# Splitting the remaining x load and first layer norm into two parts spread over the attention loop, with one score matmul group issued earlier

A Trainium2 kernel in raw Bass, reviewed for correctness before it was run.

## The reference

~~~python
import numpy as np
import jax
import jax.numpy as jnp
def _softmax(x, axis=-1):
    return jax.nn.softmax(x, axis=axis)
def _gelu(x):
    return jax.nn.gelu(x, approximate=True)
def _silu(x):
    return jax.nn.silu(x)
def _sigmoid(x):
    return jax.nn.sigmoid(x)
def _layernorm(x, axis=-1, eps=1e-05):
    m = jnp.mean(x, axis=axis, keepdims=True)
    v = jnp.var(x, axis=axis, keepdims=True)
    return (x - m) / jnp.sqrt(v + eps)
def _scatter_add(tgt, idx, src, axis=0):
    return tgt.at[idx].add(src)
def _segment_sum(src, seg, n):
    return jax.ops.segment_sum(src, seg, n)
kernel_name = 'mk_flamingo_gated_d1_seqx_r4_a8939d'
def setup_inputs(seed: int=0):
    np.random.seed(seed)
    _w = jnp.asarray
    def _rec_inputs():
        import jax
        import jax.numpy as jnp
        _rk = jax.random.key(seed)
        x = 7.22e-05 + 1 * jax.random.normal(jax.random.fold_in(_rk, 1), (16, 128, 256), jnp.float32)
        _lenS = 128 - jax.random.randint(jax.random.fold_in(_rk, 7), (16,), 0, max(1, 128 // 4) + 1, jnp.int32)
        _lenS2 = 128 - jax.random.randint(jax.random.fold_in(_rk, 8), (16,), 0, max(1, 128 // 4) + 1, jnp.int32)
        _ctx_768P = jax.random.normal(jax.random.fold_in(_rk, 11), (16, 16, 192), jnp.float32)
        _ctx_768c = jax.random.dirichlet(jax.random.fold_in(_rk, 511), 0.3 * jnp.ones((16,), jnp.float32), (16, 128))
        _ctx_768t = jnp.einsum('bsk,bkd->bsd', _ctx_768c, _ctx_768P)
        _ctx_768t = _ctx_768t * jax.lax.rsqrt(jnp.mean(jnp.square(_ctx_768t)) + 1e-12) * 0.953939
        ctx_768 = 2.09791e-05 + 1.00001 * (_ctx_768t + 0.3 * jax.random.normal(jax.random.fold_in(_rk, 611), (16, 128, 192), jnp.float32))
        _validS = jnp.arange(128)[None, :] < _lenS[:, None]
        _validS2 = jnp.arange(128)[None, :] < _lenS2[:, None]
        _causal = jnp.tril(jnp.ones((128, 128), dtype=bool))
        mask_BxS_bk0 = jnp.logical_not(jnp.broadcast_to(_validS[:, :], (16, 128)))
        _g = jax.random.normal(jax.random.fold_in(_rk, 9001), (2, 1), jnp.float32)
        _g = jnp.sign(_g) * jnp.maximum(jnp.abs(_g), 1.0) + (_g == 0) * 1.0
        g_xattn = _g[0]
        g_ffn = _g[1]
        return (x, ctx_768, mask_BxS_bk0, g_xattn, g_ffn)
    x, ctx_768, mask_BxS_bk0, g_xattn, g_ffn = _rec_inputs()
    def _L0_xattn_setup():
        import jax, jax.numpy as jnp
        import numpy as np
        NUM_HEADS = 16
        key = jax.random.key(seed)
        k1, k2, k3, k4, k5 = jax.random.split(key, 5)
        B, N, C = (4, 512, 256)
        N2, Cy = (256, 192)
        x = jax.random.normal(k1, (B, N, C), dtype=jnp.float32)
        y = jax.random.normal(k2, (B, N2, Cy), dtype=jnp.float32)
        pad_mask = jax.random.randint(k3, (B, N), 0, 2).astype(jnp.bool_)
        Wq = jax.random.normal(k4, (C, C), dtype=jnp.float32) * C ** (-0.5)
        Wkv = jax.random.normal(k5, (2 * C, Cy), dtype=jnp.float32) * Cy ** (-0.5)
        return {'x': x, 'y': y, 'pad_mask': pad_mask, 'Wq': Wq, 'Wkv': Wkv}
    _L0_xattn_all = _L0_xattn_setup()
    _L0_xattn_in = {k: v for k, v in _L0_xattn_all.items() if k in ('Wq', 'Wkv')}
    del _L0_xattn_all
    def _L0_ffn_setup():
        import jax, jax.numpy as jnp
        import numpy as np
        E = 8
        TOPK = 2
        H = 256
        I = 256
        ISH = I * 2
        B, S = (2, 256)
        key = jax.random.key(seed)
        ks = jax.random.split(key, 7)
        s = 0.02
        return {'hidden_states': jax.random.normal(ks[0], (B, S, H), jnp.float32), 'w_router': jax.random.normal(ks[1], (H, E), jnp.float32) * s, 'fc1_w': jax.random.normal(ks[2], (E, H, 2 * I), jnp.float32) * s, 'fc2_w': jax.random.normal(ks[3], (E, I, H), jnp.float32) * s, 'gate_w': jax.random.normal(ks[4], (H, ISH), jnp.float32) * s, 'up_w': jax.random.normal(ks[5], (H, ISH), jnp.float32) * s, 'down_w': jax.random.normal(ks[6], (ISH, H), jnp.float32) * s}
    _L0_ffn_all = _L0_ffn_setup()
    _L0_ffn_in = {k: v for k, v in _L0_ffn_all.items() if k in ('w_router', 'fc1_w', 'fc2_w', 'gate_w', 'up_w', 'down_w')}
    del _L0_ffn_all
    return {'x': x, 'ctx_768': ctx_768, 'mask_BxS_bk0': mask_BxS_bk0, 'g_xattn': g_xattn, 'g_ffn': g_ffn, 'L0_xattn_Wq': _L0_xattn_in['Wq'], 'L0_xattn_Wkv': _L0_xattn_in['Wkv'], 'L0_ffn_w_router': _L0_ffn_in['w_router'], 'L0_ffn_fc1_w': _L0_ffn_in['fc1_w'], 'L0_ffn_fc2_w': _L0_ffn_in['fc2_w'], 'L0_ffn_gate_w': _L0_ffn_in['gate_w'], 'L0_ffn_up_w': _L0_ffn_in['up_w'], 'L0_ffn_down_w': _L0_ffn_in['down_w']}
def reference(x, ctx_768, mask_BxS_bk0, g_xattn, g_ffn, L0_xattn_Wq, L0_xattn_Wkv, L0_ffn_w_router, L0_ffn_fc1_w, L0_ffn_fc2_w, L0_ffn_gate_w, L0_ffn_up_w, L0_ffn_down_w):
    import jax
    import jax.numpy as jnp
    def _L0_xattn_ref(x, y, pad_mask, Wq, Wkv):
        import jax, jax.numpy as jnp
        import numpy as np
        NUM_HEADS = 16
        B, N, C = x.shape
        N2 = y.shape[1]
        H = NUM_HEADS
        d = C // H
        scale = d ** (-0.5)
        q = (x @ Wq.T).reshape(B, N, H, d).transpose(0, 2, 1, 3)
        kv = (y @ Wkv.T).reshape(B, N2, 2, H, d).transpose(2, 0, 3, 1, 4)
        k, v = (kv[0], kv[1])
        attn = jnp.einsum('bhnd,bhmd->bhnm', q * scale, k)
        attn = jnp.where(pad_mask[:, None, :, None], attn, jnp.float32(-1000000000.0))
        attn = jax.nn.softmax(attn, axis=-1)
        out = jnp.einsum('bhnm,bhmd->bhnd', attn, v)
        return out.transpose(0, 2, 1, 3).reshape(B, N, C)
    def _L0_ffn_ref(hidden_states, w_router, fc1_w, fc2_w, gate_w, up_w, down_w):
        import jax, jax.numpy as jnp
        import numpy as np
        E = 8
        TOPK = 2
        H = 256
        I = 256
        ISH = I * 2
        B, S = (2, 256)
        orig_shape = hidden_states.shape
        x = hidden_states.reshape(-1, orig_shape[-1])
        logits = x @ w_router
        top_logits, top_idx = jax.lax.top_k(logits, TOPK)
        scores = jax.nn.softmax(top_logits, axis=-1)
        flat_idx = top_idx.reshape(-1)
        sorted_idx = jnp.argsort(flat_idx)
        permuted = x[sorted_idx // TOPK]
        eid = flat_idx[sorted_idx]
        out_perm = jnp.zeros((permuted.shape[0], orig_shape[-1]), x.dtype)
        for e in range(E):
            m = (eid == e).astype(x.dtype)[:, None]
            h1 = permuted * m @ fc1_w[e]
            proj, gate = jnp.split(h1, 2, axis=-1)
            out_perm = out_perm + jax.nn.silu(proj) * gate @ fc2_w[e]
        unperm = jnp.zeros_like(out_perm).at[sorted_idx].set(out_perm)
        moe_out = (unperm.reshape(-1, TOPK, orig_shape[-1]) * scores[:, :, None]).sum(axis=1)
        moe_out = moe_out.reshape(orig_shape)
        shared = jax.nn.silu(hidden_states @ gate_w) * (hidden_states @ up_w) @ down_w
        return moe_out + shared
    x = x + jnp.tanh(g_xattn[0]) * _L0_xattn_ref(_layernorm(x, axis=-1), ctx_768, mask_BxS_bk0, L0_xattn_Wq, L0_xattn_Wkv)
    x = x + jnp.tanh(g_ffn[0]) * _L0_ffn_ref(_layernorm(x, axis=-1), L0_ffn_w_router, L0_ffn_fc1_w, L0_ffn_fc2_w, L0_ffn_gate_w, L0_ffn_up_w, L0_ffn_down_w)
    return x
_drawn_inputs = setup_inputs
def setup_inputs(seed=0):
    import zlib
    import numpy as np
    out = dict(_drawn_inputs(seed))
    spreads = {}
    factors = {'L0_ffn_w_router': 6.186,
     'L0_ffn_fc1_w': 5.336,
     'L0_ffn_fc2_w': 5.33,
     'L0_ffn_gate_w': 2.735,
     'L0_ffn_up_w': 2.711,
     'L0_ffn_down_w': 2.695}
    for name, (base, spread) in spreads.items():
        noise = np.random.default_rng([zlib.crc32(name.encode()), seed]).standard_normal(out[name].shape)
        drawn = base * np.exp(spread * noise) if base else spread * noise
        out[name] = jnp.asarray(drawn.astype(out[name].dtype))
    for name, factor in factors.items():
        out[name] = (out[name] * factor).astype(out[name].dtype)
    return out
~~~

## The kernel before

This version passed the check below.

Parts that the change does not touch are left out, as marked.

~~~python
from contextlib import ExitStack
import numpy as np
import concourse.bass as bass
from concourse import mybir
ALU = mybir.AluOpType
ACT = mybir.ActivationFunctionType
F32 = mybir.dt.float32
F32R = mybir.dt.float32r
BF16 = mybir.dt.bfloat16
I32 = mybir.dt.int32
U32 = mybir.dt.uint32
U8 = mybir.dt.uint8
AX_X = mybir.AxisListType.X
P = 128
HEADS = 16
HD = 16
PIECES = 6
VW = 32
NV = 8
K_ROWS = [(0, 0), (0, 1), (0, 2), (1, 3), (1, 4), (2, 5)]
Q_ROWS = [(0, 0), (0, 3), (0, 5), (1, 1), (1, 4), (2, 2)]
TURN = 8
CLAMPED = "the tables are clamped to this range on the chip"
HEAD = 5
EPS = 1e-5
TWO_ONES = float(np.array([0x3F803F80], np.uint32).view(np.float32)[0])
# ... lines 27 to 36 left out
def build_program(nc, x, ctx_t, mask, gates, wq, wk, wv, w_router, fc1, fc2, gate_w, up_w, down_w, out):
    T, D = x.shape
    B = T // P
    G = B // 2
    TG = 2 * P
    KC = ctx_t.shape[0]
    E = w_router.shape[2]
    FI = fc1.shape[2] // 2
    ISH = gate_w.shape[2]
    R = T + P
    NULL_ROW = E * R
    NT = (2 * T + E * (P - 1)) // P
    NW = -(-NT // 8)
    ROW = D + 2
    CH = 4
    NCH = B // CH
    NJ = ISH // P
    xs = nc.dram_tensor("dispatched", (NULL_ROW + P, ROW), F32, kind="Internal").ap()
    ys = nc.dram_tensor("expert_rows", (2 * T, D), F32, kind="Internal").ap()
    x_view = x.rearrange("(b p) d -> p b d", p=P)
    out_view = out.rearrange("(b p) d -> p b d", p=P)
    y_view = ys.rearrange("(p b k) d -> p b k d", p=P, k=2)
    with ExitStack() as es:
        start = {}
        def sb(name, shape, dt=F32):
            start[name] = (nc.sbuf_base + 31) // 32 * 32
            return es.enter_context(nc.sbuf_tensor(name, shape, dt))
        def over(name, place, shape, words=0):
            return nc.alloc_sbuf_tensor_at(name, shape, F32R, offset=start[place] + 4 * words)
        def sem(name):
            return es.enter_context(nc.semaphore(name))
# ... lines 68 to 81 left out
        down_s = sb("down_s", [P, NJ, D])
        x_all = sb("x_all", [P, B, D])
        xt_all = sb("xt_all", [P, 2, T])
        ctx_s = sb("ctx_s", [KC, 2, 2, TG])
# ... lines 86 to 186 left out
        act = nc.alloc_sbuf_tensor_at("act", [P, 2, FI], F32, offset=start["row_s"] + 4 * (o0 + 4 * P + 2 * FI))
        o0 += 4 * P + 4 * FI
        act_hi, act_lo = over("act_hi", "row_s", [P, 2, 2, P], o0), over("act_lo", "sig_0", [P, 2, 2, P], 4 * P)
        assert start["row_s"] + 4 * (o0 + 4 * P) <= start["past"] + 4 * 8 * NT
        row_6 = nc.alloc_sbuf_tensor_at("row_6", [P, 4, ROW], F32, offset=start["ctx_s"])
        row_7 = nc.alloc_sbuf_tensor_at("row_7", [P, 4, ROW], F32, offset=start["ctx_s"] + 4 * 4 * ROW)
        row_h = nc.alloc_sbuf_tensor_at("row_h", [P, 2, 4, ROW], F32, offset=start["hid_0"])
        rows_of = ([row_s[:, 0], row_s[:, 1], row_h[:, 0], row_h[:, 1], row_s[:, 0], row_s[:, 1]]
                   + [row_6[:, :, :], row_7[:, :, :]])
        units = [(0, 1), (2, 3), (4, 5), (6,), (7,)]
        ended = {unit[-1]: u for u, unit in enumerate(units)}
        rows_in_unit = [home[:, :, :, :].rearrange("p g m c -> p (g m) c") for home in (row_s, row_h, row_s)
                        ] + [row_6[:, :, :], row_7[:, :, :]]
        ALL_0, ALL_1 = 64 * (G - 2), 64 * 2 + 16
        y_out = v_s[:, :, :, :].rearrange("p a b c -> p (a b c)")[:, 0:4 * D].rearrange("p (r c) -> p r c", r=4)
        dst_u = slot_u[:, 0, :]
        ps = es.enter_context(nc.psum_tensor("ps", [P, 8, 512], F32))
        ps_s = ps[:, 0:2, :].rearrange("p b (h t) -> p (b h) t", h=4)
        ps_t = ps[:, 2:4, :].rearrange("p b (h t) -> p (b h) t", h=4)
        ps_o = ps[:, 4, :]
        ps_kq = ps[:, 5, :]
        ps_q0 = ps[:, 2, :]
        ps_v = ps[:, 6, :]
        ps_c = ps[:, 7, :]
        ps_x = ps_c.rearrange("p (k t) -> p k t", k=2)
        ps_m = ps_c[0:3 * HEADS, 256:256 + P // 2].bitcast(BF16)
        sums_0 = [ps[:, 5 + t // 2, D * (t % 2):D * (t % 2) + D] for t in range(CH)]
        sums = [ps[:, 4 + t, 0:D] for t in range(CH)]
        names = """x_in0 x_in1 x_rest ctx_in0 ctx_in1 wq_in wk_in wv_in kones_ok small_in wr_in ffn_in fc1_in fc2_in
            const_ok tanh_ok gates_done zero_row_ok v_ones_ok wr_ok
            ln1_var rs1_ok nm_ok xn_ok xnt_done xnt_ok k_done q_done v_done v_ok
            k1_ok k2_ok k3_ok q1_ok q2_ok q3_ok kr_ok qr_ok qst0 qst1 kst0 kst1
            s_done00 s_done01 s_done10 s_done11 max_ok00 max_ok01 max_ok10 max_ok11 pieces_ok0 pieces_ok1
            maxt_done0 maxt_done1 maxt_ok0 maxt_ok1 rows_in0 rows_in1
            st_done00 st_done01 st_done10 st_done11 probs_ok00 probs_ok01 probs_ok10 probs_ok11
            pv_done00 pv_done01 pv_done10 pv_done11 ot_ok0 ot_ok1 ot_done0 ot_done1 o_read0 o_read1
            ln2_var0 ln2_var1 rs2_ok0 rs2_ok1 xn2_ok0 xn2_ok1 dup_ok0 dup_ok1
            x2t_done xt_ok router_done lg_read dif_ok ex_ok oh_ok w_ok pos_done pos_read slots_ok cum_ok
            scat0 scat1 table_ok words_ok pads_ok pad_out dve_link pool_link
            gu0_done hid0_ok gu_done sil_ok hid_ok down_done base_ok
            tile_in0 tile_in1 tile_in2 tile_in3 xst_done xst_ok h_done silm_ok act_ok actt_done actt_ok y_done y_ok
            dst_ok ysc0 ysc1 ysc2 ysc3 y_in0 y_in1 y_in2 y_in3 y_half y_added sig_ok out_done
            fhi_ok flo_ok high_ok low_ok xlo_ok prod_ok hhi_ok f2hi_ok f2lo_ok ahi_ok""".split()
        S = {n: sem(n) for n in names}
        def four(name):
            return [[S[f"{name}{j}{h}"] for h in range(2)] for j in range(2)]
        def two(name):
            return [S[f"{name}{j}"] for j in range(2)]
        x_in0, x_in1, x_rest = S["x_in0"], S["x_in1"], S["x_rest"]
        wq_in, wk_in, wv_in, kones_ok = S["wq_in"], S["wk_in"], S["wv_in"], S["kones_ok"]
        small_in, wr_in, ffn_in, fc1_in, fc2_in = S["small_in"], S["wr_in"], S["ffn_in"], S["fc1_in"], S["fc2_in"]
        const_ok, tanh_ok, gates_done, zero_row_ok = S["const_ok"], S["tanh_ok"], S["gates_done"], S["zero_row_ok"]
        v_ones_ok, wr_ok, ln1_var, rs1_ok = S["v_ones_ok"], S["wr_ok"], S["ln1_var"], S["rs1_ok"]
        xn_ok, xnt_done, xnt_ok = S["xn_ok"], S["xnt_done"], S["xnt_ok"]
        k_done, q_done, v_done, v_ok = S["k_done"], S["q_done"], S["v_done"], S["v_ok"]
        k_ok, q_ok = [S["k1_ok"], S["k2_ok"], S["k3_ok"]], [S["q1_ok"], S["q2_ok"], S["q3_ok"]]
        kr_ok, qr_ok, nm_ok = S["kr_ok"], S["qr_ok"], S["nm_ok"]
        gu0_done, hid0_ok = S["gu0_done"], S["hid0_ok"]
        ctx_in, qst, kst, rows_in, scat = two("ctx_in"), two("qst"), two("kst"), two("rows_in"), two("scat")
        s_done, max_ok, st_done, probs_ok, pv_done = (four("s_done"), four("max_ok"), four("st_done"),
                                                      four("probs_ok"), four("pv_done"))
        pieces_ok, maxt_done, maxt_ok = two("pieces_ok"), two("maxt_done"), two("maxt_ok")
        ot_ok, ot_done, o_read, ln2_var = two("ot_ok"), two("ot_done"), two("o_read"), two("ln2_var")
        rs2_ok, xn2_ok, dup_ok = two("rs2_ok"), two("xn2_ok"), two("dup_ok")
        x2t_done, xt_ok, router_done, lg_read = S["x2t_done"], S["xt_ok"], S["router_done"], S["lg_read"]
        dif_ok, ex_ok, oh_ok, w_ok = S["dif_ok"], S["ex_ok"], S["oh_ok"], S["w_ok"]
        pos_done, pos_read, slots_ok, cum_ok = S["pos_done"], S["pos_read"], S["slots_ok"], S["cum_ok"]
        table_ok, words_ok, pad_out = S["table_ok"], S["words_ok"], S["pad_out"]
        pads_ok = S["pads_ok"]
        dve_link, pool_link = S["dve_link"], S["pool_link"]
        gu_done, sil_ok, hid_ok, down_done, base_ok = (S["gu_done"], S["sil_ok"], S["hid_ok"], S["down_done"],
                                                       S["base_ok"])
        tile_in = [S[f"tile_in{r}"] for r in range(4)]
        ysc = [S[f"ysc{r}"] for r in range(4)]
        y_got, y_half = [S[f"y_in{c}"] for c in range(4)], S["y_half"]
        xst_done, xst_ok, h_done, silm_ok, act_ok = (S["xst_done"], S["xst_ok"], S["h_done"], S["silm_ok"],
                                                     S["act_ok"])
# ... lines 264 to 287 left out
        def _(sp):
            sp.dma_start(x_all[:, 0:2, :], x_view[:, 0:2, :]).then_inc(x_in0, 16)
            def load_ctx(g):
                if g >= 2:
# ... lines 292 to 298 left out
                            sp.wait_ge(st_done[j][h], g - 1)
            def stack_k(g, piece):
                sp.wait_ge(k_ok[piece], g + 1)
                for p, row in K_ROWS:
                    if p == piece:
                        sp.dma_start(k_st[row:PIECES * HD:PIECES, g % 2].rearrange("p h t -> p (h t)"),
                                     k_pc[:, p, :]).then_inc(kst[g % 2], 16)
            def stack_q(g, piece):
                sp.wait_ge(q_ok[piece], g + 1)
                for p, row in Q_ROWS:
                    if p == piece:
                        sp.dma_start(q_st[row:PIECES * HD:PIECES, g % 2].rearrange("p h t -> p (h t)"),
                                     q_pc[:, p, :]).then_inc(qst[g % 2], 16)
            def max_rows(g, j):
                sp.wait_ge(maxt_ok[j], g + 1)
                if g >= 2:
                    sp.wait_ge(st_done[j][0], g - 1)
                    sp.wait_ge(st_done[j][1], g - 1)
                sp.dma_start(q_st[PIECES * HD:PIECES * HD + 3, g % 2, :, P * j:P * j + P],
                             mx_t[:, j, :]).then_inc(rows_in[j], 16)
            load_ctx(0)
            sp.dma_start(mask_u[:, :], mask).then_inc(small_in, 16)
            sp.dma_start(gate_r[:, :], gates).then_inc(small_in, 16)
            sp.dma_start(wv_s[:, :, :], wv).then_inc(wv_in, 16)
            sp.dma_start(x_all[:, 2:4, :], x_view[:, 2:4, :]).then_inc(x_in1, 16)
            load_ctx(1)
            sp.wait_ge(wr_ok, 1)
            sp.dma_start(wr_s[:, :, 0:E], w_router).then_inc(wr_in, 16)
            sp.dma_start(x_all[:, 4:B, :], x_view[:, 4:B, :]).then_inc(x_rest, 16)
            stack_k(0, 0)
            stack_k(0, 1)
            stack_k(0, 2)
            stack_q(0, 1)
            stack_q(0, 2)
            for s in range(2, G + 3):
                if live(s - 3):
                    max_rows(s - 3, 0)
                if live(s - 2) and s > 2:
                    stack_q(s - 2, 0)
                    stack_q(s - 2, 1)
                    stack_q(s - 2, 2)
                if live(s - 3):
                    max_rows(s - 3, 1)
                if live(s):
                    load_ctx(s)
                if live(s - 1):
                    stack_free(s - 1)
                    stack_k(s - 1, 0)
                    stack_k(s - 1, 1)
                    stack_k(s - 1, 2)
            sp.wait_ge(zero_row_ok, 1)
            sp.wait_ge(pads_ok, 1)
            pads = nc.values_load_multi_w_load_instructions(
                pad_i[0:1, :], engines=[mybir.EngineType.SP], min_val=0, max_val=NULL_ROW - P)[1]
            for e in range(E):
                sp.dma_start(xs[bass.ds(pads[e], P), :], zrow[:, :]).then_inc(pad_out, 16)
            sp.wait_ge(table_ok, 1)
            first = nc.values_load_multi_w_load_instructions(
                base_i[0:1, 0:HEAD], engines=[mybir.EngineType.SP], min_val=0, max_val=NULL_ROW,
                    skip_runtime_bounds_check_because=CLAMPED)[1]
            sp.wait_ge(scat[0], ALL_0)
            sp.wait_ge(scat[1], ALL_1)
            sp.wait_ge(pad_out, 16 * E)
# ... lines 362 to 377 left out
            for c in range(NCH - 1):
                sp.wait_ge(y_added, c + 1)
                sp.wait_ge(base_ok, CH * (c + 1))
                sp.dma_start(out_view[:, CH * c:CH * c + CH, :], x_all[:, CH * c:CH * c + CH, :]).then_inc(out_done, 16)
            for t in range(0, CH, 2):
                sp.wait_ge(base_ok, B - CH + t + 1)
                sp.dma_start(out_view[:, B - CH + t, :], x_all[:, B - CH + t, :]).then_inc(out_done, 16)
            sp.wait_ge(out_done, 16 * (NCH - 1 + CH))
        @block.gpsimd
        def _(pool):
# ... lines 388 to 410 left out
            nc.gpsimd.dma_start(xs[NULL_ROW:NULL_ROW + P, :], zrow[:, :]).then_inc(scat[1], 16)
            def power1(b0, b1, count):
                pool.wait_ge(ln1_var, count)
                nc.gpsimd.tensor_tensor(rs1[:, b0:b1], ve1[:, b0:b1], mhalf[:, b0:b1], ALU.pow).then_inc(rs1_ok, 1)
# ... lines 415 to 417 left out
                                        ALU.pow).then_inc(rs2_ok[j], 1)
            def dispatch(g):
                u = g // 2 if g < 6 else g - 3
                if g == units[u][0]:
                    pool.wait_ge(slots_ok, u + 1)
                    pool.wait_ge(w_ok, u + 1)
                    pool.wait_ge(dup_ok[0], units[u][-1] + 1)
                    pool.wait_ge(dup_ok[1], units[u][-1] + 1)
                for m in range(4):
                    if (g, m) == (G - 4, 1):
                        power2(G - 1, 0)
                    if (g, m) == (G - 3, 0):
                        power2(G - 1, 1)
                    nc.gpsimd.indirect_dma_start(
                        xs, bass.IndirectOffsetOnAxis(slot_u[:, g, m:m + 1], 0), rows_of[g][:, m, :], None,
                        bounds_check=NULL_ROW + P - 1, oob_is_err=False).then_inc(scat[u == 1], 16)
            def third(g, taken, rest, second, out, ready):
                pool.wait_ge(second, g + 1)
                if g:
                    pool.wait_ge(taken[(g - 1) % 2], 96 * ((g - 1) // 2 + 1))
                nc.gpsimd.tensor_tensor(out[:, 2, :], rest, out[:, 1, :], ALU.subtract).then_inc(ready, 1)
            power1(0, 2, 1)
            power1(2, 4, 2)
            pool.wait_ge(rs1_ok, 2)
            nc.gpsimd.memset(k_f[PIECES * HD:PIECES * HD + 3, :], TWO_ONES).then_inc(kones_ok, 1)
            pool.wait_ge(kones_ok, 1)
            third(0, kst, k_rest, k_ok[1], k_pc, k_ok[2])
            third(0, qst, q_rest, q_ok[1], q_pc, q_ok[2])
            power1(4, B, 3)
            third(1, kst, k_rest, k_ok[1], k_pc, k_ok[2])
            third(1, qst, q_rest, q_ok[1], q_pc, q_ok[2])
            for s in range(2, G + 2):
                if live(s - 3):
                    power2(s - 3, 0)
                if live(s - 6):
                    dispatch(s - 6)
                if live(s - 3):
                    power2(s - 3, 1)
                if live(s):
                    third(s, kst, k_rest, k_ok[1], k_pc, k_ok[2])
                    third(s, qst, q_rest, q_ok[1], q_pc, q_ok[2])
            dispatch(G - 4)
            dispatch(G - 3)
            dispatch(G - 2)
            dispatch(G - 1)
            def low_half(low, w, high):
                nc.gpsimd.tensor_tensor(low, w, high.bitcast(F32), ALU.subtract).then_inc(low_ok, 1)
            def scatter(t):
                r = t.c % 4
                tiles = held(pool, t.n(1))
                pool.wait_ge(pool_link, 5)
                pool.wait_ge(y_ok, tiles)
                pool.wait_ge(dst_ok, tiles)
                nc.gpsimd.indirect_dma_start(
                    ys, bass.IndirectOffsetOnAxis(dst_u[:, r:r + 1], 0), y_out[:, r, :], None,
                    bounds_check=2 * T - 1, oob_is_err=False).then_inc(ysc[r], 16)
                if isinstance(t.i, int) and t.c in (1, 3):
                    c = 2 + t.c // 2
                    tokens = slice(CH * P * c, CH * P * (c + 1))
                    pool.wait_ge(high_ok, c + 2)
                    low_half(xt_lo[:, :, tokens], xt_all[:, :, tokens], xt_hi[:, 2 * c - 4:2 * c - 2, :])
            for n, (low, w, high) in enumerate(((gate_lo, gate_s, gate_hi), (up_lo, up_s, up_hi),
                                                (down_lo, down_s, down_hi))):
                pool.wait_ge(gu_done, NJ)
                pool.wait_ge(f2lo_ok, E)
                if n == 2:
                    pool.wait_ge(down_done, 2 * CH)
                pool.wait_ge(high_ok, n + 1)
                low_half(low[:, :, :], w[:, :, :], high[:, :, :])
            expert_steps(pool, scatter)
        @block.scalar
        def _(sa):
            sa.dma_start(wk_s[:, :, :, :], wk).then_inc(wk_in, 16)
            sa.dma_start(wq_s[:, :, :, :], wq).then_inc(wq_in, 16)
            def load_experts(e):
                sa.dma_start(fc1_s[:, 2 * e:2 * e + 2, :], fc1[:, 2 * e:2 * e + 2, :]).then_inc(fc1_in, 16)
                sa.dma_start(fc2_s[:, 2 * e:2 * e + 2, :], fc2[:, 2 * e:2 * e + 2, :]).then_inc(fc2_in, 16)
            def norm1(g):
                sa.wait_ge(nm_ok, min(g + 1, 3))
                if g:
                    sa.wait_ge(xnt_done, g)
                for j in range(2):
                    b = 2 * g + j
                    nc.scalar.activation(xn[:, j, :], x_all[:, b, :], ACT.Identity, bias=nm1[:, b:b + 1],
                                         scale=rm1[:, b:b + 1]).then_inc(xn_ok, 1)
            def first(g, done, taken, out, ready, whole=ps_kq):
                sa.wait_ge(done, g + 1)
                if g:
                    sa.wait_ge(taken[(g - 1) % 2], 96 * ((g - 1) // 2 + 1))
                nc.scalar.activation(out[:, 0, :], whole, ACT.Copy).then_inc(ready, 1)
            def second(g, rest_ok, rest, out, ready):
                sa.wait_ge(rest_ok, g + 1)
                nc.scalar.activation(out[:, 1, :], rest, ACT.Copy).then_inc(ready, 1)
            def normed_t(g):
                sa.wait_ge(xnt_done, g + 1)
                if g:
                    sa.wait_ge(q_done, g)
                nc.scalar.activation(xn_t[:, :, :], ps_v.rearrange("p (k t) -> p k t", k=2),
                                     ACT.Copy).then_inc(xnt_ok, 1)
            def values_in(g):
                sa.wait_ge(v_done, g + 1)
                if g == 0:
                    sa.wait_ge(v_ones_ok, 1)
                    sa.wait_ge(tanh_ok, 1)
                if g >= 2:
                    sa.wait_ge(pv_done[0][1], g - 1)
                    sa.wait_ge(pv_done[1][1], g - 1)
# ... lines 525 to 558 left out
            def high_of_fc1(e):
                sa.wait_ge(fc1_in, 16 * E)
                nc.scalar.activation(fc1_hi[:, 2 * e:2 * e + 2, :], fc1_s[:, 2 * e:2 * e + 2, :],
                                     ACT.Copy).then_inc(fhi_ok, 1)
# ... lines 563 to 588 left out
            for s in range(2, G + 2):
# ... lines 590 to 625 left out
                if s in (2, 3, 4):
                    to, of = ((gate_s, gate_w), (up_s, up_w), (down_s, down_w))[s - 2]
                    sa.dma_start(to[:, :, :], of).then_inc(ffn_in, 16)
            def high_of_fc2(e):
                sa.wait_ge(fc2_in, 16 * E)
                nc.scalar.activation(fc2_hi[:, 2 * e:2 * e + 2, :], fc2_s[:, 2 * e:2 * e + 2, :],
                                     ACT.Copy).then_inc(f2hi_ok, 1)
# ... lines 633 to 732 left out
            for t in range(1, CH, 2):
                sa.wait_ge(base_ok, B - CH + t + 1)
                sa.dma_start(out_view[:, B - CH + t, :], x_all[:, B - CH + t, :]).then_inc(out_done, 16)
        @block.vector
        def _(ve):
# ... lines 738 to 749 left out
            nc.vector.memset(cum[:, :], 0.0).then_inc(cum_ok, 1)
            def stats(b0, b1):
                for b in range(b0, b1):
                    nc.vector.bn_stats(st1[:, b, :], x_all[:, b, :]).then_inc(dve_link, 1)
                links[0] += b1 - b0
                ve.wait_ge(dve_link, links[0])
# ... lines 756 to 759 left out
                nc.vector.tensor_scalar(ve1[:, b0:b1], mv1[:, b0:b1, 1], EPS, None, ALU.add).then_inc(ln1_var, 1)
            def first_norm(b0, b1, count):
                ve.wait_ge(rs1_ok, count)
                link(nc.vector.tensor_tensor(rm1[:, b0:b1], rs1[:, b0:b1], mask_f[:, b0:b1], ALU.mult))
                nc.vector.scalar_tensor_tensor(nm1[:, b0:b1], mv1[:, b0:b1, 0], -1.0, rm1[:, b0:b1],
                                               ALU.mult, ALU.mult).then_inc(nm_ok, 1)
            def gated(j):
                ve.wait_ge(sig_ok, j + 1)
# ... lines 768 to 804 left out
            def residual(g, j):
                ve.wait_ge(o_read[j], g + 1)
                xb = x_all[:, 2 * g + j, :]
                link(nc.vector.tensor_tensor(xb, xb, atts[j], ALU.add))
                link(nc.vector.bn_stats(st2[:, :], xb))
# ... lines 810 to 812 left out
            def norm2(g, j):
# ... lines 814 to 817 left out
                elif 4 <= g < G - 2:
                    ve.wait_ge(scat[0], 64 * 2)
                nc.vector.tensor_scalar(rows_of[g][:, 2 * j, 0:D], x_all[:, 2 * g + j, :], mv2[:, g % 2, j, 0:1],
                                        rs2[:, g % 2, j:j + 1], ALU.subtract, ALU.mult).then_inc(xn2_ok[j], 1)
            def logits(g):
# ... lines 823 to 871 left out
                    return
                u, n = ended[g], 2 * len(units[ended[g]])
                ve.wait_ge(ex_ok, u + 1)
                link(nc.vector.tensor_scalar(den[:, 0:n, :], ex[:, 0:n, :], 1.0, None, ALU.add))
                link(nc.vector.reciprocal(sc1[:, 0:n, :], den[:, 0:n, :]))
                rows = rows_in_unit[u].rearrange("p (j k) c -> p j k c", k=2)
                link(nc.vector.tensor_scalar(rows[:, :, 0, D + 1:D + 2], sc1[:, 0:n, :], tg[:, 1:2], None, ALU.mult))
                nc.vector.tensor_tensor(rows[:, :, 1, D + 1:D + 2], rows[:, :, 0, D + 1:D + 2], ex[:, 0:n, :],
                                        ALU.mult).then_inc(dve_link, 1)
                links[0] += 1
                half = 4 * (u == len(units) - 1)
                nc.vector.tensor_copy(rows_in_unit[u][:, :, D], dest_f[:, half:half + 2 * n]).then_inc(w_ok, 1)
                ve.wait_ge(w_ok, u + 1)
                if n == 4:
                    link(nc.vector.tensor_scalar(dest_f[:, :], dest_f[:, :], -8.0, None, ALU.add))
            link(nc.vector.memset(v_s[:, :, :, :], 0.0))
            ones = v_s[:, :, :, :].rearrange("p a j (h e) -> p (a j h) e", e=VW)[:, :, HD:HD + 1]
            nc.vector.memset(ones, 1.0).then_inc(v_ones_ok, 1)
            ve.wait_ge(x_in0, 16)
            stats(0, 2)
            ve.wait_ge(small_in, 32)
            link(nc.vector.tensor_copy(mask_f[:, :], mask_u[:, :].bitcast(U8)))
            first_norm(0, 2, 1)
            ve.wait_ge(x_in1, 16)
            stats(2, 4)
            first_norm(2, 4, 2)
            rest(0, ps_kq, k_ok[0], k_pc, k_ok[2], k_rest, kr_ok)
            rest(0, ps_q0, q_ok[0], q_pc, q_ok[2], q_rest, qr_ok)
            ve.wait_ge(x_rest, 16)
            stats(4, B)
            rest(1, ps_kq, k_ok[0], k_pc, k_ok[2], k_rest, kr_ok)
            first_norm(4, B, 3)
            ve.wait_ge(const_ok, 11)
            nc.vector.tensor_copy(e_f[:, :], e_i[:, :]).then_inc(dve_link, 1)
            nc.vector.tensor_copy(t_f[:, :], t_i[:, :]).then_inc(dve_link, 1)
            links[0] += 2
            link(nc.vector.tensor_copy(dest_f[:, :], dest_i[:, :]))
            link(nc.vector.tensor_scalar(er_f[:, :], e_f[:, :], float(R), None, ALU.mult))
            relink()
            for s in range(2, G + 2):
                if live(s - 2):
                    maxima(s - 2, 0, 0)
                if live(s - 5):
                    places(s - 5)
                if live(s - 4):
                    norm2(s - 4, 0)
                    norm2(s - 4, 1)
                if live(s - 2):
                    maxima(s - 2, 0, 1)
                if live(s - 3):
                    attended(s - 3, 0)
                if live(s - 2):
                    pieces(s - 2, 0)
                if live(s - 3):
                    residual(s - 3, 0)
                if live(s - 2):
                    maxima(s - 2, 1, 0)
                if live(s - 1):
                    rest(s - 1, ps_kq, q_ok[0], q_pc, q_ok[2], q_rest, qr_ok)
                if live(s - 5):
                    weights(s - 5)
                if live(s - 2):
                    maxima(s - 2, 1, 1)
                if live(s - 4):
                    logits(s - 4)
                if live(s - 2):
                    pieces(s - 2, 1)
                if live(s - 4):
                    choice(s - 4)
                    chosen(s - 4)
                if live(s - 3):
                    attended(s - 3, 1)
                if live(s):
                    rest(s, ps_kq, k_ok[0], k_pc, k_ok[2], k_rest, kr_ok)
                if live(s - 3):
                    residual(s - 3, 1)
                relink()
            def sum_and_add(c, at, banks):
                for t in range(CH):
                    ve.wait_ge(down_done, c * CH + t + 1 if c >= 1 else (t | 1) + 1)
                    xb = x_all[:, at + t, :] if isinstance(at, int) else x_all[:, bass.ds(at + t, 1), :].rearrange(
                        "p a d -> p (a d)")
                    nc.vector.scalar_tensor_tensor(xb, banks[t], tg[:, 1:2], xb, ALU.mult, ALU.add
                                                   ).then_inc(base_ok, 1)
            def times(c, j):
                ve.wait_ge(sil_ok, j + 1)
                nc.vector.tensor_tensor(hid_1[:, j, :], ps[:, BANKS_1[j % 2][1], :], sil_sh[:, j % 2], ALU.mult
                                        ).then_inc(hid_ok, 1)
            def low_of_fc1(e):
                ve.wait_ge(fhi_ok, e + 1)
                nc.vector.tensor_tensor(fc1_lo[:, 2 * e:2 * e + 2, :], fc1_s[:, 2 * e:2 * e + 2, :],
                                        fc1_hi[:, 2 * e:2 * e + 2, :].bitcast(F32), ALU.subtract).then_inc(flo_ok, 1)
            def low_of_fc2(e):
                ve.wait_ge(f2hi_ok, e + 1)
                nc.vector.tensor_tensor(fc2_lo[:, 2 * e:2 * e + 2, :], fc2_s[:, 2 * e:2 * e + 2, :],
                                        fc2_hi[:, 2 * e:2 * e + 2, :].bitcast(F32), ALU.subtract).then_inc(f2lo_ok, 1)
            def table():
                ve.wait_ge(pos_done, len(units))
                link(nc.vector.tensor_copy(c_f[:, :], ps_c[0:1, 224:232]))
                nc.vector.tensor_tensor(pad_f[:, :], er_f[0:1, :], c_f[:, :], ALU.add).then_inc(dve_link, 1)
                links[0] += 1
                link(nc.vector.tensor_scalar(c_up[:, :], c_f[:, :], float(P - 1), None, ALU.add))
                nc.vector.tensor_copy(pad_i[:, :], pad_f[:, :]).then_inc(pads_ok, 1)
                link(nc.vector.tensor_scalar(c_sh[:, :], c_up[:, :], 7, None, ALU.logical_shift_right))
                link(nc.vector.tensor_copy(nt_f[:, :], c_sh[:, :]))
# ... lines 977 to 990 left out
                link(nc.vector.scalar_tensor_tensor(base_f[:, :], t_f[:, :], float(P), base_f[:, :], ALU.mult, ALU.add))
                nc.vector.tensor_scalar(base_i[:, :], base_f[:, :], float(NULL_ROW), None, ALU.min).then_inc(table_ok, 1)
                link(nc.vector.tensor_scalar(eid_i[:, 0:NT], eid_f[:, :], float(E - 1), None, ALU.min))
                link(nc.vector.tensor_tensor(eid_s[:, :], eid_i[:, :], bits[:, :], ALU.logical_shift_left))
                link(nc.vector.reduce_sum(word_f[:, :], eid_s[:, :].rearrange("o (w r) -> o w r", r=8), AX_X))
# ... lines 996 to 1093 left out
            def add_expert(c, k):
                xc = x_all[:, CH * c:CH * c + CH, :]
                if k == 0:
                    ve.wait_ge(y_got[c], 16)
# ... lines 1098 to 1127 left out
        def _(pe):
# ... lines 1129 to 1141 left out
            def keys(g):
                if g == 0:
                    pe.wait_ge(wk_in, 16)
                elif g == 1:
                    pe.wait_ge(kr_ok, 1)
# ... lines 1147 to 1154 left out
            def queries(g):
                pe.wait_ge(xnt_ok, g + 1)
                if g == 0:
                    pe.wait_ge(wq_in, 16)
                else:
                    pe.wait_ge(kr_ok, g + 1)
# ... lines 1161 to 1176 left out
            def values_proj(g):
                if g == 0:
                    pe.wait_ge(wv_in, 16)
                pe.wait_ge(xnt_ok, g + 1)
                for j in range(2):
# ... lines 1182 to 1184 left out
                last.then_inc(v_done, 1)
            def scores(g, j, h):
                if (j, h) == (0, 0):
                    pe.wait_ge(qst[g % 2], 96 * (g // 2 + 1))
# ... lines 1189 to 1213 left out
            def scores_t(g, j, h):
                if h == 0:
# ... lines 1216 to 1220 left out
                    else:
                        pe.wait_ge(kones_ok, 1)
                else:
                    pe.wait_ge(probs_ok[j][0], g + 1)
# ... lines 1225 to 1250 left out
            def tokens_t(g):
                pe.wait_ge(xn2_ok[0], g + 1)
                pe.wait_ge(xn2_ok[1], g + 1)
                pe.wait_ge(maxt_ok[1], min(g + 2, G))
                if g:
                    pe.wait_ge(lg_read, g)
# ... lines 1257 to 1263 left out
            def router(g):
                if g == 0:
                    pe.wait_ge(wr_in, 16)
                pe.wait_ge(xt_ok, g + 1)
                pe.wait_ge(maxt_ok[0], min(g + 3, G))
                for j in range(2):
                    for k in range(2):
# ... lines 1271 to 1274 left out
            def positions(g):
# ... lines 1276 to 1279 left out
                pe.wait_ge(cum_ok, u + 1)
                pe.wait_ge(maxt_ok[1], min(g + 3, G))
                for j in range(n):
                    at = ps_c[:, 192 + 8 * j:200 + 8 * j]
# ... lines 1284 to 1296 left out
            def gate_0(j):
                if j == 0:
                    pe.wait_ge(ffn_in, 48)
                    pe.wait_ge(xt_ok, 2)
                    pe.wait_ge(v_ok, G)
# ... lines 1302 to 1308 left out
                                     xt_all[:, k, 0:CH * P], start=k == 0, stop=k == 1)
            def up_0(j):
                for k in range(2):
                    last = nc.tensor.matmul(ps[:, BANKS_0[j % 2][1], :], up_s[:, k, P * j:P * j + P],
                                            xt_all[:, k, 0:CH * P], start=k == 0, stop=k == 1)
                last.then_inc(gu0_done, 1)
            def down_0():
                pe.wait_ge(hid0_ok, NJ)
                for t in range(CH):
                    for i in range(NJ):
                        last = nc.tensor.matmul(sums_0[t], hid_0[:, i, P * t:P * t + P], down_s[:, i, :],
                                                start=i == 0, stop=i == NJ - 1)
                    last.then_inc(down_done, 1)
            pe.wait_ge(cum_ok, 1)
            def warm(count):
                for n in range(count):
                    nc.tensor.matmul(ps[:, 0, 0:P], ones_b[:, :], ones_b[:, :], start=True, stop=True)
            warm(56)
            pe.wait_ge(small_in, 32)
            pe.wait_ge(const_ok, 11)
            nc.tensor.matmul(ps_c[:, 0:2], ones_r[:, :], gate_r[:, :], start=True, stop=True).then_inc(gates_done, 1)
            warm(24)
            normed_t(0)
            keys(0)
            queries(0)
            keys(1)
            values_proj(0)
            normed_t(1)
            values_proj(1)
            scores(0, 0, 0)
            scores(0, 0, 1)
            for s in range(2, G + 2):
                if live(s - 1):
                    queries(s - 1)
                if live(s - 2):
                    scores(s - 2, 1, 0)
                    max_t(s - 2, 0)
                if live(s - 3):
                    values(s - 3, 1, 0)
                    values(s - 3, 1, 1)
                if live(s - 2):
                    scores(s - 2, 1, 1)
                if live(s - 4):
                    router(s - 4)
                if live(s):
                    normed_t(s)
                    keys(s)
                if live(s - 3):
                    values_t(s - 3, 1)
                if live(s - 2):
                    scores_t(s - 2, 0, 0)
                    max_t(s - 2, 1)
                if live(s):
                    values_proj(s)
                if live(s - 2):
                    scores_t(s - 2, 0, 1)
                if live(s - 1):
                    scores(s - 1, 0, 0)
                if live(s - 4):
                    positions(s - 4)
# ... lines 1369 to 1372 left out
                if live(s - 1):
                    scores(s - 1, 0, 1)
                if live(s - 2):
                    values_t(s - 2, 0)
# ... lines 1377 to 1440 left out
            def down(c, j):
# ... lines 1442 to 1445 left out
                for t in range(CH):
# ... lines 1447 to 1449 left out
                    if j == NJ - 1:
                        last.then_inc(down_done, 1)
            pe.wait_ge(fc1_in, 16 * E)
            pe.wait_ge(fc2_in, 16 * E)
            pe.wait_ge(flo_ok, E)
            pe.wait_ge(f2lo_ok, E)
# ... lines 1456 to 1511 left out
def kernel(x, ctx_768, mask_BxS_bk0, g_xattn, g_ffn, L0_xattn_Wq, L0_xattn_Wkv, L0_ffn_w_router,
# ... lines 1513 to 1544 left out
    args = [nc.dram_tensor(n, a.shape, mybir.dt.from_np(a.dtype), kind="ExternalInput").ap()
            for n, a in arrays.items()]
    out = nc.dram_tensor("out", (batch * seq, d), F32, kind="ExternalOutput").ap()
# ... lines 1548 to 1551 left out
~~~

## The change

The version shortens the kernel's start by no longer loading and normalising all of x from block 4 onward in one go. Blocks 4 and 5 get their own load on `x_in2` and their own statistics and first norm. Blocks 6 to 15 load after the first stacking DMAs, with their statistics, power and norm work placed inside loop trips 2 and 3. `norm1` waits for a fourth count of `nm_ok`, and TensorE issues `scores(0, 0, 0)` ahead of `values_proj(1)` so that attention starts sooner.

~~~diff
--- before.py
+++ after.py
@@ -211,9 +211,9 @@
         ps_x = ps_c.rearrange("p (k t) -> p k t", k=2)
         ps_m = ps_c[0:3 * HEADS, 256:256 + P // 2].bitcast(BF16)
         sums_0 = [ps[:, 5 + t // 2, D * (t % 2):D * (t % 2) + D] for t in range(CH)]
         sums = [ps[:, 4 + t, 0:D] for t in range(CH)]
-        names = """x_in0 x_in1 x_rest ctx_in0 ctx_in1 wq_in wk_in wv_in kones_ok small_in wr_in ffn_in fc1_in fc2_in
+        names = """x_in0 x_in1 x_in2 x_rest ctx_in0 ctx_in1 wq_in wk_in wv_in kones_ok small_in wr_in ffn_in fc1_in fc2_in
             const_ok tanh_ok gates_done zero_row_ok v_ones_ok wr_ok
             ln1_var rs1_ok nm_ok xn_ok xnt_done xnt_ok k_done q_done v_done v_ok
             k1_ok k2_ok k3_ok q1_ok q2_ok q3_ok kr_ok qr_ok qst0 qst1 kst0 kst1
             s_done00 s_done01 s_done10 s_done11 max_ok00 max_ok01 max_ok10 max_ok11 pieces_ok0 pieces_ok1
@@ -231,9 +231,9 @@
         def four(name):
             return [[S[f"{name}{j}{h}"] for h in range(2)] for j in range(2)]
         def two(name):
             return [S[f"{name}{j}"] for j in range(2)]
-        x_in0, x_in1, x_rest = S["x_in0"], S["x_in1"], S["x_rest"]
+        x_in0, x_in1, x_in2, x_rest = S["x_in0"], S["x_in1"], S["x_in2"], S["x_rest"]
         wq_in, wk_in, wv_in, kones_ok = S["wq_in"], S["wk_in"], S["wv_in"], S["kones_ok"]
         small_in, wr_in, ffn_in, fc1_in, fc2_in = S["small_in"], S["wr_in"], S["ffn_in"], S["fc1_in"], S["fc2_in"]
         const_ok, tanh_ok, gates_done, zero_row_ok = S["const_ok"], S["tanh_ok"], S["gates_done"], S["zero_row_ok"]
         v_ones_ok, wr_ok, ln1_var, rs1_ok = S["v_ones_ok"], S["wr_ok"], S["ln1_var"], S["rs1_ok"]
@@ -323,14 +323,15 @@
             sp.dma_start(x_all[:, 2:4, :], x_view[:, 2:4, :]).then_inc(x_in1, 16)
             load_ctx(1)
             sp.wait_ge(wr_ok, 1)
             sp.dma_start(wr_s[:, :, 0:E], w_router).then_inc(wr_in, 16)
-            sp.dma_start(x_all[:, 4:B, :], x_view[:, 4:B, :]).then_inc(x_rest, 16)
+            sp.dma_start(x_all[:, 4:6, :], x_view[:, 4:6, :]).then_inc(x_in2, 16)
             stack_k(0, 0)
             stack_k(0, 1)
             stack_k(0, 2)
             stack_q(0, 1)
             stack_q(0, 2)
+            sp.dma_start(x_all[:, 6:B, :], x_view[:, 6:B, :]).then_inc(x_rest, 16)
             for s in range(2, G + 3):
                 if live(s - 3):
                     max_rows(s - 3, 0)
                 if live(s - 2) and s > 2:
@@ -442,9 +443,9 @@
             nc.gpsimd.memset(k_f[PIECES * HD:PIECES * HD + 3, :], TWO_ONES).then_inc(kones_ok, 1)
             pool.wait_ge(kones_ok, 1)
             third(0, kst, k_rest, k_ok[1], k_pc, k_ok[2])
             third(0, qst, q_rest, q_ok[1], q_pc, q_ok[2])
-            power1(4, B, 3)
+            power1(4, 6, 3)
             third(1, kst, k_rest, k_ok[1], k_pc, k_ok[2])
             third(1, qst, q_rest, q_ok[1], q_pc, q_ok[2])
             for s in range(2, G + 2):
                 if live(s - 3):
@@ -452,8 +453,10 @@
                 if live(s - 6):
                     dispatch(s - 6)
                 if live(s - 3):
                     power2(s - 3, 1)
+                if s == 3:
+                    power1(6, B, 4)
                 if live(s):
                     third(s, kst, k_rest, k_ok[1], k_pc, k_ok[2])
                     third(s, qst, q_rest, q_ok[1], q_pc, q_ok[2])
             dispatch(G - 4)
@@ -492,9 +495,9 @@
             def load_experts(e):
                 sa.dma_start(fc1_s[:, 2 * e:2 * e + 2, :], fc1[:, 2 * e:2 * e + 2, :]).then_inc(fc1_in, 16)
                 sa.dma_start(fc2_s[:, 2 * e:2 * e + 2, :], fc2[:, 2 * e:2 * e + 2, :]).then_inc(fc2_in, 16)
             def norm1(g):
-                sa.wait_ge(nm_ok, min(g + 1, 3))
+                sa.wait_ge(nm_ok, min(g + 1, 4))
                 if g:
                     sa.wait_ge(xnt_done, g)
                 for j in range(2):
                     b = 2 * g + j
@@ -896,12 +899,12 @@
             stats(2, 4)
             first_norm(2, 4, 2)
             rest(0, ps_kq, k_ok[0], k_pc, k_ok[2], k_rest, kr_ok)
             rest(0, ps_q0, q_ok[0], q_pc, q_ok[2], q_rest, qr_ok)
-            ve.wait_ge(x_rest, 16)
-            stats(4, B)
+            ve.wait_ge(x_in2, 16)
+            stats(4, 6)
             rest(1, ps_kq, k_ok[0], k_pc, k_ok[2], k_rest, kr_ok)
-            first_norm(4, B, 3)
+            first_norm(4, 6, 3)
             ve.wait_ge(const_ok, 11)
             nc.vector.tensor_copy(e_f[:, :], e_i[:, :]).then_inc(dve_link, 1)
             nc.vector.tensor_copy(t_f[:, :], t_i[:, :]).then_inc(dve_link, 1)
             links[0] += 2
@@ -944,8 +947,13 @@
                 if live(s):
                     rest(s, ps_kq, k_ok[0], k_pc, k_ok[2], k_rest, kr_ok)
                 if live(s - 3):
                     residual(s - 3, 1)
+                if s == 2:
+                    ve.wait_ge(x_rest, 16)
+                    stats(6, B)
+                if s == 3:
+                    first_norm(6, B, 4)
                 relink()
             def sum_and_add(c, at, banks):
                 for t in range(CH):
                     ve.wait_ge(down_done, c * CH + t + 1 if c >= 1 else (t | 1) + 1)
@@ -1333,10 +1341,10 @@
             queries(0)
             keys(1)
             values_proj(0)
             normed_t(1)
+            scores(0, 0, 0)
             values_proj(1)
-            scores(0, 0, 0)
             scores(0, 0, 1)
             for s in range(2, G + 2):
                 if live(s - 1):
                     queries(s - 1)
~~~

## The check

The check is the build for the chip, then a run in the instruction-level simulator with its race detector on. The run must end, and the outputs must be finite and agree with the reference within bounds. The ways it can end:

A. it passes
B. a data race: two accesses to the same memory (SBUF, PSUM or DRAM) that nothing orders, a PSUM bank conflict among them
C. a semaphore race: a wait that different increments can meet, or an increment or clear that is not ordered with a wait and can change what the wait sees
D. deadlock or hang: instructions wait on each other for ever, whether the build finds the cycle, the simulator stops, or the run times out
E. NaN or inf turns up in an output or on the way
F. wrong values: finite, but they differ from the reference by more than the check allows
G. a read of memory that was never written or still holds another tile's data, or an access out of bounds
H. the build refuses the kernel: no space, an operand or instruction that the hardware rules do not allow, or a check of the builder such as low-precision accumulation
I. the chip stops the program with an error

## The review, before the run

With 16 batches, B = 16 and G = 8. `live(g)` is not shown, but its uses imply 0 <= g < G.

**First norm of blocks 6 to 15 against its consumers: the main risk.**
- `nm_ok` is raised once per `first_norm`: (0,2), (2,4), (4,6), then (6,B). It reaches 4 only after `first_norm(6, B, 4)`.
- `norm1(3)` now executes `sa.wait_ge(nm_ok, min(g + 1, 4))`, so it needs that fourth count. Group 3 is blocks 6 and 7, so the wait is genuinely required.
- Before the change, count 3 covered every block from 4 onward and was reached ahead of the loop.

TensorE in trip s = 3 runs `queries(2)`, some group 0 and 1 work, then `normed_t(3)` and `keys(3)`. The body of TensorE's `normed_t` is not shown. It must wait on `xn_ok` from `norm1(3)`, because it transposes `xn`. `keys(3)` therefore sits behind `nm_ok >= 4` in an in-order stream.

VectorE in trip 3 runs `rest(3, ps_kq, k_ok[0], ...)`, then `residual(0, 1)`, and only then `if s == 3: first_norm(6, B, 4)`. `rest(3)` subtracts `k_pc[:, 0, :]` from `ps_kq`, so it needs `k_ok[0] >= 4`. That count comes from ScalarE's `first(3, ...)`, which waits `k_done >= 4`, which comes from `keys(3)`.

The cycle is:
- VectorE `rest(3)` waits for ScalarE `first(3)`.
- `first(3)` waits for TensorE `keys(3)`.
- `keys(3)` stands behind `normed_t(3)`.
- `normed_t(3)` waits for ScalarE `norm1(3)`.
- `norm1(3)` waits for `nm_ok` = 4.
- `nm_ok` = 4 comes from VectorE `first_norm(6, B, 4)`, which stands behind `rest(3)`.

Issuing `norm1(3)` earlier on ScalarE would not help, since the missing increment is on VectorE.

There is a second knot. GpSimd in trip 3 runs `power2(0, 0)` and `power2(0, 1)` before `power1(6, B, 4)`. `power2(0, 1)` needs the second-norm variance from `residual(0, 1)`, which VectorE also places after `rest(3)`. So `rs1_ok` = 4 is stuck behind the same instruction. Moving only the VectorE call ahead of `rest(3)` would still hang.

Earlier trips are clean. `first_norm(4, 6, 3)` is before the loop, so `norm1(2)`, `normed_t(2)`, `keys(2)` and `rest(2)` can run in trip 2. `stats(6, B)` follows at the end of that trip.

**Loads.** `x_in2` is issued before the first stacking DMAs. `x_rest` follows `stack_q(0, 2)`, whose inputs come from pre-loop work. Each load has its own semaphore of 16, and VectorE waits for each before its statistics. The regions 4:6 and 6:B are disjoint. No race found.

**Norm tables.** `ve1`, `rs1`, `rm1` and `nm1` are written in disjoint column ranges. `ln1_var` and `rs1_ok` count 1 to 4 in order, matching `power1(..., 4)` and `first_norm(..., 4)`. VectorE's `dve_link` count stays consistent in Python, since both additions stand before `relink()`.

**Moved scores.** `scores(0, 0, 0)` writes the score banks 0 and 1. `values_proj(1)` uses the value bank, so there is no bank overlap. The score needs the group 0 stacks, which come from earlier keys and queries. ScalarE's exact order here is not shown, which leaves a small further chance of a hang.

**Resources and numerics.** The names list grows to 148 semaphores, under the 256 on the core, of which some are reserved. No new SBUF or PSUM is taken, and the arithmetic is the same over different column ranges.

Least trust: the placement of `first_norm(6, B, 4)` after `rest(s, ...)` in VectorE's trip 3, with `power1(6, B, 4)` after `power2(0, 1)` on GpSimd.

Chances: A 3%, B 1%, C 1%, D 93%, E 0.5%, F 0.5%, G 0.5%, H 0.4%, I 0.1%.

Forecast: D

## The result

The version deadlocked.

~~~text
DeadlockException: Deadlock detected!
simulate(): machine quiescent with 37 timeline(s) still parked — deadlock:
  core 0 I-1053: parked on SemWait { wait: SyncWait { sync_type: semaphore, id: 123, ant_name: Some("nm_ok"), wait_mode: sem_ge_imm, wait_value: Some(4), wait_reg: None }, receive_overhead_ns: 4 }
  core 0 I-133: parked on SemWait { wait: SyncWait { sync_type: semaphore, id: 161, ant_name: Some("st_done10"), wait_mode: sem_ge_imm, wait_value: Some(1), wait_reg: None }, receive_overhead_ns: 0 }
  core 0 I-1818: parked on SemWait { wait: SyncWait { sync_type: semaphore, id: 144, ant_name: Some("s_done01"), wait_mode: sem_ge_imm, wait_value: Some(2), wait_reg: None }, receive_overhead_ns: 11 }
  core 0 I-3182: parked on DeviceAcquire { device: Engine { engine: PE, component: WAIT_STAGE }, role: OTHER, parts: DeviceParts { mask: 65535, mode: 0 } }
  core 0 I-3182: parked on SemWait { wait: SyncWait { sync_type: semaphore, id: 164, ant_name: Some("probs_ok01"), wait_mode: sem_ge_imm, wait_value: Some(1), wait_reg: None }, receive_overhead_ns: 29 }
  core 0 I-3183: parked on DeviceAcquire { device: Engine { engine: PE, component: WAIT_STAGE }, role: OTHER, parts: DeviceParts { mask: 65535, mode: 0 } }
  core 0 I-3184: parked on DeviceAcquire { device: Engine { engine: PE, component: WAIT_STAGE }, role: OTHER, parts: DeviceParts { mask: 65535, mode: 0 } }
  core 0 I-3185: parked on DeviceAcquire { device: Engine { engine: PE, component: WAIT_STAGE }, role: OTHER, parts: DeviceParts { mask: 65535, mode: 0 } }
  core 0 I-3186: parked on DeviceAcquire { device: Engine { engine: PE, component: WAIT_STAGE }, role: OTHER, parts: DeviceParts { mask: 65535, mode: 0 } }
  core 0 I-3187: parked on DeviceAcquire { device: Engine { engine: PE, component: WAIT_STAGE }, role: OTHER, parts: DeviceParts { mask: 65535, mode: 0 } }
  core 0 I-3188: parked on DeviceAcquire { device: Engine { engine: PE, component: WAIT_STAGE }, role: OTHER, parts: DeviceParts { mask: 65535, mode: 0 } }
  core 0 I-3189: parked on DeviceAcquire { device: Engine { engine: PE, component: WAIT_STAGE }, role: OTHER, parts: DeviceParts { mask: 65535, mode: 0 } }
  core 0 I-670: parked on SemWait { wait: SyncWait { sync_type: semaphore, id: 132, ant_name: Some("k2_ok"), wait_mode: sem_ge_imm, wait_value: Some(3), wait_reg: None }, receive_overhead_ns: 8 }
  Core 0: ACT waits for DVE, DVE waits for PE, PE waits for ACT.
  The program has branches, so an instruction said to be still to come may never run.
[cut]
~~~

## The repair

A later version passed the same check. Against the failing version:

~~~diff
--- before.py
+++ after.py
@@ -448,19 +448,19 @@
             third(1, kst, k_rest, k_ok[1], k_pc, k_ok[2])
             third(1, qst, q_rest, q_ok[1], q_pc, q_ok[2])
             for s in range(2, G + 2):
                 if live(s - 3):
                     power2(s - 3, 0)
                 if live(s - 6):
                     dispatch(s - 6)
                 if live(s - 3):
                     power2(s - 3, 1)
-                if s == 3:
+                if s == 2:
                     power1(6, B, 4)
                 if live(s):
                     third(s, kst, k_rest, k_ok[1], k_pc, k_ok[2])
                     third(s, qst, q_rest, q_ok[1], q_pc, q_ok[2])
             dispatch(G - 4)
             dispatch(G - 3)
             dispatch(G - 2)
             dispatch(G - 1)
             def low_half(low, w, high):
@@ -906,18 +906,20 @@
             first_norm(4, 6, 3)
             ve.wait_ge(const_ok, 11)
             nc.vector.tensor_copy(e_f[:, :], e_i[:, :]).then_inc(dve_link, 1)
             nc.vector.tensor_copy(t_f[:, :], t_i[:, :]).then_inc(dve_link, 1)
             links[0] += 2
             link(nc.vector.tensor_copy(dest_f[:, :], dest_i[:, :]))
             link(nc.vector.tensor_scalar(er_f[:, :], e_f[:, :], float(R), None, ALU.mult))
             relink()
             for s in range(2, G + 2):
+                if s == 3:
+                    first_norm(6, B, 4)
                 if live(s - 2):
                     maxima(s - 2, 0, 0)
                 if live(s - 5):
                     places(s - 5)
                 if live(s - 4):
                     norm2(s - 4, 0)
                     norm2(s - 4, 1)
                 if live(s - 2):
                     maxima(s - 2, 0, 1)
@@ -945,20 +947,18 @@
                 if live(s - 3):
                     attended(s - 3, 1)
                 if live(s):
                     rest(s, ps_kq, k_ok[0], k_pc, k_ok[2], k_rest, kr_ok)
                 if live(s - 3):
                     residual(s - 3, 1)
                 if s == 2:
                     ve.wait_ge(x_rest, 16)
                     stats(6, B)
-                if s == 3:
-                    first_norm(6, B, 4)
                 relink()
             def sum_and_add(c, at, banks):
                 for t in range(CH):
                     ve.wait_ge(down_done, c * CH + t + 1 if c >= 1 else (t | 1) + 1)
                     xb = x_all[:, at + t, :] if isinstance(at, int) else x_all[:, bass.ds(at + t, 1), :].rearrange(
                         "p a d -> p (a d)")
                     nc.vector.scalar_tensor_tensor(xb, banks[t], tg[:, 1:2], xb, ALU.mult, ALU.add
                                                    ).then_inc(base_ok, 1)
             def times(c, j):
~~~

## Which parts matter

Each of these was run through the same check:

- only the part of the repair at lines 457 to 457 (from `if s == 3:`) of the failing version: deadlocked, as before
- only the part of the repair at lines 915 to 915 (from `if live(s - 2):`) of the failing version: deadlocked, as before
- only the part of the repair at lines 954 to 955 (from `if s == 3:`) of the failing version: deadlocked, as before
- the repair without its part at lines 457 to 457 (from `if s == 3:`) of the failing version: deadlocked, as before
- the repair without its part at lines 915 to 915 (from `if live(s - 2):`) of the failing version: deadlocked, as before
- the repair without its part at lines 954 to 955 (from `if s == 3:`) of the failing version: failed with a data race ("RaceCondition: Single-core race (core 0) / WRITE(rm1) without proper synchronization with prior op READ(rm1) which is Activation instruction #52, but this WRITE is only synchronized with Activation instructions through #49. / Prior Instruction I-1098 : ACT Activation wait:S[xnt_done]>=4 out=[dt.float32@work_set:[[3584, 128], [1, 256]]] in=[dt.float32@x_all_set+2048:[[4096, 128], [1, 256]], dt.float32@nm1_set+8:[[16, 128], [1, 1]], dt.float32@rm1_set+8:[[16, 128], [1, 1]], 0] func=ActivationFunctionType.Identity  update:S[xn_ok]++1")

## Why

The fault is where the work for blocks 6 to 15 was put: `first_norm(6, B, 4)` near the end of VectorE's trip 3, and `power1(6, B, 4)` in GpSimd's trip 3. ScalarE needs the result earlier. `norm1(3)` carries `sa.wait_ge(nm_ok, min(g + 1, 4))`, which is 4. Before the change, count 3 covered blocks 4 onward and was raised ahead of the loop.

Code order on the three engines of the cycle:
- ScalarE is parked at `nm_ok` >= 4, which is `norm1(3)` or a later `norm1`. Its first increment of `probs_ok01` has not happened. The loop lines that place `norm1` are left out, so the order is inferred from the stop. The parked `norm1` must be issued ahead of that increment.
- TensorE is parked at `probs_ok01` >= 1. It has not yet raised `s_done01` to 2, which by the names is `scores(1, 0, 1)`, issued in trip 2 as `scores(s - 1, 0, 1)`. So TensorE is still in trip 2, most likely in the left-out lines 1369 to 1372 just before that call.
- VectorE is parked at `s_done01` >= 2. By the count that is `maxima(s - 2, 0, 1)` with s = 3. `rest(3)`, `residual(0, 1)` and `first_norm(6, B, 4)` all stand behind it.

So ScalarE waits for VectorE's `first_norm`. VectorE waits for TensorE's scores. TensorE waits for ScalarE's probabilities. The tool says the same: "ACT waits for DVE, DVE waits for PE, PE waits for ACT."

GpSimd is a second obstacle. It is parked at `k2_ok` >= 3, which is `third(2, ...)` in trip 2. That count comes from ScalarE's `second(2, ...)`, evidently behind the parked `norm1`. The trip 3 `power1(6, B, 4)` stands after it, so `rs1_ok` could not reach 4 either. The SyncE wait on `st_done10` is a consequence, not part of the cycle.

The repair moves both producers ahead of these waits:
- `power1(6, B, 4)` goes to trip 2, before `third(2, ...)`. It then needs only `ln1_var` = 4, from `stats(6, B)` at the end of VectorE's trip 2. The failing run shows VectorE in trip 3, past `stats(6, B)`, without `nm_ok` = 4.
- `first_norm(6, B, 4)` goes to the top of trip 3, before any `maxima` of that trip.

The runs of parts show that each move is needed. Moving only `power1` deadlocks, because VectorE still stops at `maxima` first. Adding only the early `first_norm` deadlocks, and so does the repair without its `power1` line, because `rs1_ok` stays at 3.

The third part deletes the old `first_norm`. Deleting it alone deadlocks. Keeping it beside the other two parts removes the deadlock but brings a race. The second `first_norm` rewrites `rm1` with nothing to order it after a ScalarE activation that reads it. The message shows `x_all_set+2048`, which is 8 x 256, and `rm1_set+8`, so the read is of block 8, in `norm1(4)`.

The repair cures the fault, since the order of work now has no cycle. The split load, the `x_in2` semaphore and the earlier `scores(0, 0, 0)` are unchanged in the passing version, so they needed no mending.

Not settled: exactly where ScalarE issues `norm1(3)`, and the exact TensorE call that is parked. The tool also warns that a branch may skip an instruction still to come.

## On a chip

It would most likely hang on a chip too, because three in-order engine streams wait on semaphores that only one another can raise. The Trainium skill's "Debugging Trainium Hangs" names an unsatisfiable set of semaphore waits as a cause of kernel hangs, and an execute that outlives its limit ends as `NRT_TIMEOUT` or status 1204. No chip run is shown.

## The review in hindsight

The letter and the misplaced lines were right. The deciding step was seeing that `nm_ok` = 4 is needed by `norm1(3)` but raised only after VectorE's other trip 3 work. The claim that moving only the VectorE call would still hang agrees with the run of the repair without its `power1` line.

The place of the stop was wrong. The review wrote "Earlier trips are clean." and put VectorE at `rest(3)` and TensorE at `normed_t(3)`. The run stopped sooner: TensorE and GpSimd were still in trip 2, and VectorE was at the second `maxima` of trip 3. The review treated a ScalarE issue of `norm1(3)` ahead of trip 3 only as no help. It did not follow what ScalarE would then hold back.

ScalarE's loop is left out, so its order could not be read. VectorE's and TensorE's could: `maxima(s - 2, 0, 1)` stands ahead of `first_norm`, and `scores(s - 1, 0, 1)` feeds it from TensorE's trip 2. With the ScalarE order that the stop implies, moving `first_norm` just ahead of `rest(3)` would not have been early enough even with `power1` moved (not run). For GpSimd the review named `power2(0, 1)`; the run was held by `third(2, ...)`.

## What to carry to other kernels

When work that ran before a pipelined loop is moved into one of its trips, find the first consumer on every engine, which may run a trip ahead, and check that no wait in front of the new place depends on work behind that consumer. Trace the whole chain: here the power on GpSimd and the norm on VectorE both had to move, and either alone still deadlocked. When a producer is moved, delete the old copy, since a second run of it can race with readers.
